# A change to a kernel

A Trainium2 kernel in raw Bass. Each change is traced through the code before it is run; then its result is given, and at the end why.

## The inputs

From the reference program:

~~~python
kernel_name = 'mk_audio_tower_d2_tok_audfeat512_r4_ba1c73'
~~~

The reference program's inputs, by name, type and shape:

~~~text
x: float32 [32, 750, 64]
L0_tok_W: float32 [1024, 128]
L0_tok_b: float32 [128]
L0_tok_gamma: float32 [128]
L0_tok_beta: float32 [128]
L0_attn_A_log: float32 [128, 16]
L0_attn_ln_gamma: float32 [128]
L0_attn_ln_beta: float32 [128]
L0_attn_delta_W: float32 [128, 1]
L0_attn_delta_b: float32 [1]
L0_attn_B_W: float32 [128, 2048]
L0_attn_B_b: float32 [2048]
L0_attn_C_W: float32 [128, 2048]
L0_attn_C_b: float32 [2048]
L0_attn_D_W: float32 [128, 128]
L0_attn_D_b: float32 [128]
L0_attn_D_scale: float32 [128]
L0_attn_key_W: float32 [128, 64]
L0_attn_key_b: float32 [64]
L0_attn_recall_W: float32 [64, 128]
L0_attn_recall_b: float32 [128]
L0_attn_gate_W: float32 [128, 1]
L0_attn_gate_b: float32 [1]
L0_attn_M: float32 [64, 64]
L0_ffn_w_gating: float32 [128, 6]
L0_ffn_gamma: float32 [128]
L0_ffn_w1: float32 [6, 128, 512]
L0_ffn_w2: float32 [6, 512, 128]
L1_attn_qkv_w: float32 [384, 128]
L1_attn_qkv_b: float32 [384]
L1_attn_rpb: float32 [16, 13]
L1_attn_proj_w: float32 [128, 128]
L1_attn_proj_b: float32 [128]
L1_ffn_router_w: float32 [11, 128]
L1_ffn_W1: float32 [6, 128, 341]
L1_ffn_b1: float32 [6, 341]
L1_ffn_W2: float32 [6, 341, 128]
L1_ffn_b2: float32 [6, 128]
~~~

## The kernel

This version passes the check below. Parts that the changes do not touch are left out, as marked.

~~~python
import math
from contextlib import ExitStack
import concourse.bass as bass
from concourse import mybir
def audio_tower(nc, t, out):
    f32 = mybir.dt.float32
    f32r = mybir.dt.float32r
    ALU = mybir.AluOpType
    ACT = mybir.ActivationFunctionType
    AX = mybir.AxisListType.X
    B, L, D = out.shape
    CB = 4
    NCH = B // CB
    NP = NCH // 2
    CT = CB * L
    TOK = B * L
# ... lines 17 to 44 left out
    names = [("tok_b", 1), ("ln_gamma", 1), ("ln_beta", 1), ("D_b", 1), ("D_scale", 1),
# ... lines 46 to 52 left out
    with ctx:
        def sb(name, shape, dt=f32):
            return ctx.enter_context(nc.sbuf_tensor("s_" + name, shape, dt))
        def sem(name):
            return ctx.enter_context(nc.semaphore(name))
        xfm = sb("xfm", [128, TOK])
        xnfm = sb("xnfm", [128, TOK])
# ... lines 60 to 74 left out
        rstd, rstd2 = rs2[:, :, 0], rs2[:, :, 1]
# ... lines 76 to 80 left out
        xs = sb("xs", [L, 2, CB, D])
# ... lines 82 to 114 left out
        def bank(b, parts=128, n=CT):
            return psum[0:parts, b, 0:n]
# ... lines 117 to 139 left out
                 else self.eng.wait_ge(self.sem, self.base + self.n))
            def loop(self, trips, per):
                start = self.base + self.n
                with self.eng.Fori(0, trips) as i:
                    self.base, self.n = start + i * per, 0
                    yield i
                    assert self.n == per, (self.n, per)
                self.base, self.n = start + trips * per, 0
        def stage_end(eng, k):
            eng.drain().then_inc(stage_done, 1)
            eng.wait_ge(stage_done, 4 * (k - 4))
        def fm(tile, c):
            return tile[:, bass.ds(c * CT, CT)]
        def seqs(tile, c):
            return tile[:, bass.ds(c * CB, CB), :]
        def col(name, k=0):
            return cols[:, at[name] + k:at[name] + k + 1]
        class Norm:
            def __init__(self, tag, n, second=False):
                self.n = n
                self.var_ready = sem(tag + "_var_ready")
                self.rstd_ready = sem(tag + "_rstd_ready")
                self.xs_ready = sem(tag + "_xs_ready")
                if second:
                    self.xs1_ready = sem(tag + "_xs1_ready")
                self.xT_ready = sem(tag + "_xT_ready")
                self.xT_free = sem(tag + "_xT_free")
        def norm_stats(dve, nm, step, src, u, two=False):
            for j in range(CB):
                step.add(dve.bn_stats(stat[:, u, j, :], src[:, j, :]))
            step.wait(True)
            for j in range(CB):
                ins = dve.bn_aggr(mv[:, u, j, :], stat[:, u, j, :])
            if two:
                step.add(ins)
                step.wait(True)
                var = mv[:, u, :, 1]
                step.add(dve.tensor_scalar(pa2[:, u, 0, :], var, EPS, None, ALU.add))
                step.add(dve.tensor_scalar(pa2[:, u, 1, :], var, 1.0 + EPS, EPS * EPS, ALU.mult, ALU.add))
                step.wait()
                step.add(dve.reciprocal(inv2[:, :], pa2[:, u, 0, :]))
                step.wait()
                ins = dve.tensor_tensor(pa2[:, u, 1, :], pa2[:, u, 1, :], inv2[:, :], ALU.mult)
            ins.then_inc(nm.var_ready, 1)
        def norm_pool(pool, nm, step, u, c, ready, two):
            if two:
                wait_apart(pool, nm.xs1_ready, c + 1)
                last = pool.tensor_tensor(rs2[:, u], pa2[:, u], mhalf2[:, :, :], ALU.pow)
            else:
                step.add(pool.tensor_scalar(pa[:, u, :], mv[:, u, :, 1], 1.0, EPS, ALU.mult, ALU.add))
                step.wait()
                last = pool.tensor_tensor(rstd[:, u, :], pa[:, u, :], mhalf, ALU.pow)
            last.then_inc(ready, 1)
        def norm_apply(dve, nm, u, c, two=False):
            dve.wait_ge(nm.xT_ready, nm.n * (c + 1))
            if two:
                dve.wait_ge(nm.xs1_ready, c + 1)
            for j in range(CB):
                ins = dve.tensor_scalar(xs[:, u, j, :], H[:, bass.ds(c * CB + j, 1), :].rearrange("p a d -> p (a d)"),
                                        mv[:, u, j, 0:1], rstd[:, u, j:j + 1], ALU.subtract, ALU.mult)
            ins.then_inc(nm.xs_ready, 1)
        def norm_second(act, nm, u, c, keep=None):
            wait_apart(act, nm.xs_ready, c + 1)
            if keep is None:
                wait_apart(act, nm.xT_ready, nm.n * (c + 1))
            for j in range(CB):
                dst = xs1[:, u, j, :]
                if keep is not None:
                    dst = keep[:, bass.ds(c * CB + j, 1), :].rearrange("p a d -> p (a d)")
                ins = act.activation(dst, xs[:, u, j, :], ACT.Identity, scale=rstd2[:, u, j:j + 1], bias=0.0)
            ins.then_inc(nm.xs1_ready, 1)
        def norm_transposes(pe, nm, u, c, banks):
            for w in range(nm.n):
                if w:
                    pe.wait_ge(nm.xs1_ready, c + 3)
                else:
                    pe.wait_ge(nm.xs_ready, c + 1)
                pe.wait_ge(nm.xT_free, nm.n * c + w + 1)
                b = banks[w if nm.n == 2 else u]
                for j in range(CB):
                    ins = pe.transpose(psum[:, b, j * L:(j + 1) * L], (xs1 if w else xs)[:, u, j, :], ident[0:L, 0:L])
                ins.then_inc(nm.xT_ready, 1)
        def norm_copies(act, nm, u, c, banks, scale=None, bias=None, dst=xfm, hi=None):
            for w in range(nm.n):
                wait_apart(act, nm.xT_ready, 2 * nm.n + nm.n * c + w + 1)
                b = banks[w if nm.n == 2 else u]
                if w == 0:
                    if nm.n == 1 and hi is not None:
                        ins = act.activation(fm(hi, u), bank(b), ACT.Copy)
                    else:
                        ins = act.activation(dst[:, u] if dst is lgx else fm(dst, c), bank(b), ACT.Copy)
                else:
                    act.activation(fm(hi, c), bank(b), ACT.Identity, scale=scale, bias=bias)
                    ins = act.activation(fm(xnfm, c), bank(b), ACT.Identity, scale=scale, bias=bias)
                ins.then_inc(nm.xT_free, 1)
        fresh()
        w_emb = take(4, 2, D)
        xg = take(2, 4, CB * G)
        y_fm = take(2, CT)
        yn = take(2, CB, D, parts=L)
        xs1 = take(2, CB, D, parts=L)
        fill_done = sem("fill_done")
        nA = Norm("a", 2, True)
        nA0 = sem("a_var0_ready"), sem("a_rstd0_ready")
        stat0 = take(2, CB, 6, parts=L)
        mv0 = take(2, CB, 2, parts=L)
        rstd0 = take(2, CB, parts=L)
        pa0 = take(2, CB, parts=L)
        nm0 = take(2, CB, parts=L)
        nmr0 = take(2, CB, parts=L)
        xg_ready = [sem("xg_ready0"), sem("xg_ready1")]
        part_ready = [sem("part_ready%d" % j) for j in range(4)]
        A_ready = sem("A_ready")
        y_mm = sem("y_mm")
        y_fm_ready = sem("y_fm_ready")
        yT_ready = sem("yT_ready")
        yT_free = sem("yT_free")
        fresh()
        bufB = take(2, TOK)
        bufC = take(2, TOK)
        th = take(2, TOK)
        ea = take(TOK)
        ra = take(2, TOK)
        dl = take(1 + TOK)
        wBC = sb("wBC", [128, 2, 2, D])
        NPAIR = NS // 2
        split_hi = sb("split_hi", [128, NT1 * D], f32r)
        split_lo = sb("split_lo", [128, NT1 * D], f32r)
        w_hi, w_lo = (x[:, 0:8 * D].rearrange("p (s u k d) -> p s u k d", s=2, u=2, k=2) for x in (split_hi, split_lo))
        v1_hi, v1_lo = (x[:, :].rearrange("p (n f) -> p n f", n=NT1) for x in (split_hi, split_lo))
        xn_hi = sb("xn_hi", [128, TOK], f32r)
        xn_lo = sb("xn_lo", [128, TOK], f32r)
        w_hi_ready, w_split, x_split = sem("w_hi_ready"), sem("w_split"), sem("x_split")
        part = sb("part", [128, 2, NH])
        mean = sb("mean", [128, 2])
        skip_b = sb("skip_b", [128, 1])
        delta_mm, delta_act, delta_read = sem("delta_mm"), sem("delta_act"), sem("delta_read")
        wBC_ready = sem("wBC_ready")
        bc_mm = sem("bc_mm")
        bc_free = sem("bc_free")
        Y_zero, Y_added = sem("Y_zero"), sem("Y_added")
        th_ready, ea_ready, ra_ready = sem("th_ready"), sem("ea_ready"), sem("ra_ready")
        th_free, ea_free, ra_free = sem("th_free"), sem("ea_free"), sem("ra_free")
        mean_ready = sem("mean_ready")
        prod_ready = sem("prod_ready")
        skip_mm = sem("skip_mm")
        last_read, y_summed = sem("last_read"), sem("y_summed")
        fresh()
        Y = xnfm
        sig = take(2, CT)
        cF = take(2, CT)
        lgx = take(2, CT)
        lg = take(B, NE, parts=L)
        nC = Norm("c", 1, True)
        hm_mm = sem("hm_mm")
        sig_ready = sem("sig_ready")
        hm_free = sem("hm_free")
        cF_ready = sem("cF_ready")
        cT_ready = sem("cT_ready")
        cT_free = sem("cT_free")
        lg_mm, lg_free = sem("lg_mm"), sem("lg_free")
        BP = 2 * CB
        ex = take(B, NE, parts=L)
        cand = take(B, NE, parts=L)
        r1 = take(B, parts=L)
        r2 = take(B, parts=L)
        r3 = take(B, parts=L)
        r4 = take(B, parts=L)
        prio = sb("prio", [128, 16])
        rt_a, rt_b = sem("rt_a"), sem("rt_b")
        ohE = take(NP, NE, BP, parts=L)
        ohS = take(NE, BP, parts=L)
        cum = take(NP, NE, BP, parts=L)
        rank = take(NE, BP, parts=L)
        rest = take(NE, BP, parts=L)
        before = take(L, parts=L)
        ones = take(L, parts=L)
        sign = take(NE, parts=L)
        first_n = take(NE, parts=L)
        token = take(B, XD - D, parts=L)
        thr = take(NE, NTHR, parts=1)
        tile_no = take(NTILE, parts=1)
        tile_at = take(NTILE, NE, parts=1)
        tile_rest = take(NTILE, parts=1)
        over = take(NE, NTHR, parts=1)
        n_tiles = take(NE, parts=1)
        n_listed = take(NE, parts=1)
# ... lines 327 to 397 left out
        P_hi, P_lo = (x[0:OH, 2 * CT:4 * CT].rearrange("p (u t) -> p u t", u=2) for x in (xn_hi, xn_lo))
        spread_r = xn_hi[0:OH, 4 * CT:4 * CT + K * D].rearrange("p (o d) -> p o d", o=K)
# ... lines 400 to 412 left out
        fh = xnfm[:, :].rearrange("p (e j t) -> p e j t", e=4, j=FT)
# ... lines 414 to 418 left out
        def product_slot(c, o):
            if o == 0:
                return pv[:, c % 2]
            return xnfm[:, o * CT:(o + 1) * CT] if c == 0 else pv_t[:, o % 2]
# ... lines 423 to 585 left out
        def _(pool):
# ... lines 587 to 601 left out
            def rstd_stream(c):
                pool.wait_ge(nA.var_ready, c + 1)
                norm_pool(pool, nA, step, c % 2, c, nA.rstd_ready, True)
            def split_x(c):
                pool.wait_ge(nA.xT_free, 2 + 2 * c + 2)
                pool.tensor_tensor(fm(xn_lo, c), fm(xnfm, c), fm(xn_hi, c).bitcast(f32), ALU.subtract)\
# ... lines 608 to 646 left out
            for i in range(NP):
                pool.wait_ge(nC.xs1_ready, 2 + 2 * i + 2)
# ... lines 649 to 696 left out
            def projection_bias(c):
                pool.wait_ge(nE.xs_ready, c + 1)
# ... lines 699 to 712 left out
            step.wait()
            for c in range(NCH + 2):
                add_expert(c - 3, NE)
                if 2 <= c <= NCH:
                    projection_bias(c - 1)
                if c + 1 < NCH:
                    rstd_e(c + 1)
                if c == 0:
                    projection_bias(0)
                add_expert(c - 2, 1)
                if 1 <= c <= NCH:
                    rstd_f(c - 1)
                add_expert(c - 2, 2)
                add_expert(c - 2, 3)
                add_expert(c - 2, 4)
                add_expert(c - 2, 5)
                if c < NCH:
                    weighted_sum(c, lambda: second_share(c - 1) if c else None)
                elif c == NCH:
                    second_share(c - 1)
            stage_end(pool, 5)
        @block.scalar
        def _(act):
            for j in range(4):
                act.dma_start(w_emb[:, j], t["w_emb"][:, j]).then_inc(part_ready[j], 16)
            act.preload_act_table_set("natural_log_exp_and_others")
            act.wait_ge(cols_ready, 16)
            act.activation(A_pos[:, :], cols[:, at["A_log"]:at["A_log"] + NS], ACT.Exp).then_inc(prep_act, 1)
            act.sem_inc(y_fm_ready, 2)
            act.sem_inc(nA.xT_free, 2)
            def load_table(func, k):
                act.activation(unused[:, k:k + 1], ident[:, 0:1], func)
            def bias_copy(c):
                u = c % 2
                act.wait_ge(y_mm, c + 3)
                act.wait_ge(yT_ready, c + 1)
                act.activation(y_fm[:, u], bank(u), ACT.Identity, bias=col("tok_b"), scale=1.0)\
                    .then_inc(y_fm_ready, 1)
            def embed_norm(c):
                u = c % 2
                act.wait_ge(nA0[1], c + 1)
                if c >= 2:
                    act.wait_ge(nA.var_ready, c - 1)
                for j in range(CB):
                    ins = act.activation(yn[:, u, j, :], bank_tm(2 + u)[:, j, :], ACT.Identity,
                                         scale=rstd0[:, u, j:j + 1], bias=nmr0[:, u, j:j + 1])
                ins.then_inc(yT_free, 1)
            def softplus(c):
                d = dl[:, 1 + c * CT:1 + c * CT + CT]
                act.wait_ge(delta_read, 2 + c + 1)
                act.activation(d, d, ACT.Exp).then_inc(delta_act, 1)
                act.wait_ge(delta_act, 2 * c + 1)
                act.activation(d, d, ACT.Ln, bias=1.0, scale=1.0).then_inc(delta_act, 1)
            def weights_hi(i, s):
                act.wait_ge(wBC_ready, 16 * i + 16)
                act.activation(w_hi[:, s], wBC[:, :, :, :], ACT.Copy).then_inc(w_hi_ready, 1)
            def first_minus(lo, hi):
                a, b = lo * CT, hi * CT
                act.wait_ge(delta_act, 2 * hi)
                return act.activation(ea[:, a:b], dl[:, 1 + a:1 + b], ACT.Exp, scale=A_neg[:, 0:1])
            def first_plus(lo, hi):
                a, b = lo * CT, hi * CT
                act.wait_ge(delta_act, 2 * hi)
                return act.activation(ra[:, 0, a:b], dl[:, a:b], ACT.Exp, scale=A_pos[:, 0:1])
            act.sem_inc(nA.xs1_ready, 2)
            bias_copy(0)
            for c in range(NCH + 2):
                if c == NCH - 1:
                    act.wait_ge(A_ready, 1)
                    first_minus(0, NP)
# ... lines 783 to 794 stand in the diff
                if c == 1:
                    weights_hi(0, 0)
                if c == NCH + 1:
                    first_minus(NP, NCH - 1)
            act.sem_inc(bc_free, NH)
            softplus(NCH - 1)
            first_minus(NCH - 1, NCH).then_inc(ea_ready, 1)
            load_table(ACT.Tanh, 0)
            def tanh(n, u):
                wait_apart(act, th_free, n + 1)
                act.activation(th[:, u], dl[:, 1:1 + TOK], ACT.Tanh, scale=A_half[:, bass.ds(n, 1)])\
                    .then_inc(th_ready, 1)
            def exp_minus(n):
                wait_apart(act, ea_free, n + 1)
                act.activation(ea, dl[:, 1:1 + TOK], ACT.Exp, scale=A_neg[:, bass.ds(n, 1)])\
                    .then_inc(ea_ready, 1)
            def exp_plus(n, u):
                wait_apart(act, ra_free, n + 1)
                act.activation(ra[:, u], dl[:, 0:TOK], ACT.Exp, scale=A_pos[:, bass.ds(n, 1)])\
                    .then_inc(ra_ready, 1)
            def decays(i):
                tanh(i * 2, 0)
                exp_minus(i * 2)
                exp_plus(i * 2, 0)
                tanh(i * 2 + 1, 1)
                exp_plus(i * 2 + 1, 1)
                exp_minus(i * 2 + 1)
            def group(tile, u, h):
                return tile[:, u, h * HB * CT:(h + 1) * HB * CT].rearrange("p (s n) -> p s n", s=HB)
            def mean_of(n, u):
                wait_apart(act, bc_free, NH + (n * 2 + 1) * NH)
                act.activation(part[:, u], part[:, u], ACT.Identity, scale=1.0 / TOK,
                               accum_out=mean[:, u:u + 1]).then_inc(mean_ready, 1)
            def silus(i, us=(0, 1), first=False):
                for u in us:
                    n = i * 2 + u
                    act.wait_ge(prod_ready, n + 1)
                    for h in range(NH):
                        wait_apart(act, bc_mm, n * 2 * NH + h + 1)
                        act.activation(group(bufB, u, h), psum[:, h * HB:(h + 1) * HB, 0:CT], ACT.Silu,
                                       bias=cols[:, bass.ds(n + at["B_b"], 1)], scale=1.0,
                                       accum_out=part[:, u, h:h + 1]).then_inc(bc_free, 1)
                    if not first:
                        act.wait_ge(Y_added, 16 * n - 16)
                    for h in range(NH):
                        wait_apart(act, bc_mm, n * 2 * NH + NH + h + 1)
                        act.activation(group(bufC, u, h), psum[:, h * HB:(h + 1) * HB, 0:CT], ACT.Silu,
                                       bias=cols[:, bass.ds(n + at["C_b"], 1)], scale=1.0).then_inc(bc_free, 1)
                        if h == 0:
                            mean_of(n, u)
            act.wait_ge(delta_act, 2 * NCH)
            tanh(0, 0)
            first_plus(NP, NCH).then_inc(ra_ready, 1)
            silus(0, (0,), True)
            exp_plus(1, 1)
            tanh(1, 1)
            exp_minus(1)
            weights_hi(1, 1)
            silus(0, (1,), True)
            with act.Fori(0, NPAIR // 2 - 1) as i:
                for s in range(2):
                    decays(i * 2 + s + 1)
                    weights_hi(i * 2 + s + 2, s)
                    silus(i * 2 + s + 1)
            decays(NPAIR - 1)
            silus(NPAIR - 1)
            load_table(ACT.Sigmoid, 0)
            for h in range(NH):
                act.wait_ge(skip_mm, h + 1)
                act.activation(Y[:, h * HB * CT:(h + 1) * HB * CT].rearrange("p (s n) -> p s n", s=HB),
                               psum[:, h * HB:(h + 1) * HB, 0:CT], ACT.Identity, bias=skip_b[:, 0:1], scale=1.0)\
                    .then_inc(y_summed, 1)
            act.sem_inc(nC.xT_free, 2)
            def gate_of(c):
                act.wait_ge(hm_mm, c + 1)
                act.wait_ge(hm_free, c + 1)
                act.activation(sig[:, c % 2], bank(2 + c % 2), ACT.Sigmoid, bias=col("gate_b"), scale=1.0)\
# ... lines 872 to 877 left out
            act.sem_inc(nC.xs1_ready, 2)
# ... lines 879 to 891 left out
            act.mul(qb, col("qkv_b"), SCALE).then_inc(qb_ready, 1)
            act.wait_ge(qb_ready, 1)
            act.sem_inc(nE.xT_free, 2)
# ... lines 895 to 916 left out
            def normed_e(c):
                u = 1 - c % 2
                act.wait_ge(nE.rstd_ready, c + 1)
                act.wait_ge(nE.xT_ready, c + 1)
                for j in range(CB):
                    ins = act.activation(xs[:, u, j, :], H[:, c * CB + j, :], ACT.Identity,
                                         scale=rstd[:, u, j:j + 1], bias=nmr[:, u, j:j + 1])
                ins.then_inc(nE.xs_ready, 1)
# ... lines 925 to 931 left out
            act.sem_inc(nF.xT_free, 2)
            act.sem_inc(f_free, 2)
            def gelus(f, lo, hi):
                if not 0 <= f < NCH:
                    return
                for layer, e, j in FFN[lo:hi]:
                    if layer == 1:
                        i = tile_no1(f, e, j)
                        if j == 0:
                            if e == NE:
                                last_read = (f - 1) * NU + NE + 1
                            elif e < 2:
                                last_read = (f - 1) * NU + e + 5
                            elif e < 4:
# ... lines 946 to 951 left out
                        act.activation(fr[:, j] if e == NE else fh[:, e % 4, j], bank(i % 2), ACT.Gelu,
                                       bias=b1r[:, j:j + 1] if e == NE else col("b1", 2 * e + j), scale=1.0)\
                            .then_inc(f_free, 1)
            def rest_out(f):
# ... lines 956 to 960 left out
                act.activation(ftmp[:, g % 3], bank((2, 4)[g % 2]), ACT.Copy).then_inc(fr_out, 1)
            def qkv_out(c):
                for k, b in enumerate(qkv_banks(c)):
                    act.wait_ge(qkv_mm, c * 3 + k + 1)
                    act.activation(qkv[:, c % 2, k], bank(b), ACT.Identity,
                                   bias=qb if k == 0 else col("qkv_b", k),
                                   scale=SCALE if k == 0 else 1.0).then_inc(qkv_ready, 1)
            def scores_out(c):
                act.wait_ge(S_mm, 4 * (c + 1))
                act.activation(S_fm, bank(3, OH), ACT.Identity, bias=col("rpb_mid")[0:OH], scale=1.0).then_inc(S_ready, 1)
# ... lines 971 to 977 left out
            def normed_f(c):
                u = c % 2
                act.wait_ge(nF.rstd_ready, c + 1)
                act.wait_ge(nF.xT_ready, c + 1)
                for j in range(CB):
                    ins = act.activation(xs[:, u, j, :], H[:, c * CB + j, :], ACT.Identity,
                                         scale=rstd[:, u, j:j + 1], bias=nmr[:, u, j:j + 1])
                ins.then_inc(nF.xs_ready, 1)
            def shares_out(c):
                act.wait_ge(PT_ready, c + 1)
                act.activation(P_hi[:, c % 2], bank(3, OH), ACT.Copy).then_inc(P_hi_ready, 1)
# ... lines 989 to 1006 left out
            for c in range(1, NCH + 2):
# ... lines 1008 to 1016 left out
                if c <= NCH:
                    normed_f(c - 1)
                    norm_copies(act, nF, (c - 1) % 2, c - 1, (5, 5), hi=xn_hi)
# ... lines 1020 to 1022 left out
                if c == 1:
                    normed_e(2)
                if c >= NCH:
                    rest_out(c - 2)
                gelus(c - 1, 0, 6)
                if c < NCH:
                    rest_out(c - 2)
                gelus(c - 1, 6, 12)
                if c + 1 < NCH:
                    norm_copies(act, nE, c % 2, c + 1, (7, 7))
                gelus(c - 1, 12, 14)
            stage_end(act, 5)
        @block.vector
        def _(dve):
            step = Tally(dve, dve_step)
            dve.wait_ge(wload, N_PREP)
            dve.wait_ge(cols_ready, 16)
            step.add(dve.tensor_tensor(w_D[:, :], wprep[:, 0, :], rows[:, 3, :], ALU.mult))
            step.add(dve.tensor_tensor(skip_b[:, 0:1], col("D_b"), col("D_scale"), ALU.mult))
            dve.wait_ge(prep_act, 1)
            step.add(dve.tensor_scalar(A_c[:, :], A_pos[:, :], 1e-4, None, ALU.is_gt))
            step.wait()
            step.add(dve.scalar_tensor_tensor(A_inj[:, :], A_pos[:, :], -1e-12, A_c[:, :], ALU.add, ALU.mult))
            step.wait()
            step.add(dve.tensor_scalar(A_inj[:, :], A_inj[:, :], 1e-12, None, ALU.add))
            step.wait()
            step.add(dve.tensor_scalar(A_half[:, :], A_inj[:, :], 0.5, None, ALU.mult))
            step.add(dve.tensor_scalar(A_neg[:, :], A_inj[:, :], -1.0, None, ALU.mult))
            step.add(dve.reciprocal(A_c[:, :], A_inj[:, :]))
            step.wait()
            dve.tensor_scalar(A_c[:, :], A_c[:, :], 0.5, None, ALU.mult).then_inc(A_ready, 1)
            def row(k):
                return rows[0:L, k:k + 1, :].to_broadcast([L, CB, D])
            def embed_stats(c):
                u = c % 2
                dve.wait_ge(yT_ready, c + 3)
                for j in range(CB):
                    step.add(dve.bn_stats(stat0[:, u, j, :], bank_tm(2 + u)[:, j, :]))
            def embed_moments(c):
                u = c % 2
                for j in range(CB):
                    ins = dve.bn_aggr(mv0[:, u, j, :], stat0[:, u, j, :])
                ins.then_inc(nA0[0], 1)
            def scale_row(c):
                dve.wait_ge(yT_free, 2 + c + 1)
                step.add(dve.tensor_tensor(yn[:, c % 2], yn[:, c % 2], row(0), ALU.mult))
            def shift_row(c):
                step.add(dve.tensor_tensor(seqs(H, c), yn[:, c % 2], row(1), ALU.add))
            def stream_stats(c):
                u = c % 2
                for j in range(CB):
                    step.add(dve.bn_stats(stat[:, u, j, :], seqs(H, c)[:, j, :]))
            def stream_moments(c):
                u = c % 2
                for j in range(CB):
                    ins = dve.bn_aggr(mv[:, u, j, :], stat[:, u, j, :])
                step.add(ins)
                step.wait()
                var = mv[:, u, :, 1]
                step.add(dve.tensor_scalar(pa2[:, u, 0, :], var, EPS, None, ALU.add))
                step.add(dve.tensor_scalar(pa2[:, u, 1, :], var, 1.0 + EPS, EPS * EPS, ALU.mult, ALU.add))
                step.wait()
                step.add(dve.reciprocal(inv2[:, :], pa2[:, u, 0, :]))
                step.wait()
                dve.tensor_tensor(pa2[:, u, 1, :], pa2[:, u, 1, :], inv2[:, :], ALU.mult).then_inc(nA.var_ready, 1)
            def stream_norm(c):
                dve.wait_ge(nA.rstd_ready, c + 1)
                norm_apply(dve, nA, c % 2, c, True)
            DELTA_CAP = math.log(math.expm1(0.5))
            def weights_lo(i, s):
# ... lines 1093 to 1098 stand in the diff
                                  ALU.add, ALU.min).then_inc(delta_read, 1)
            def memory_weight():
                dve.wait_ge(prep_mm, 1)
                dve.tensor_copy(MR[:, :], psum[0:64, 7, 0:D]).then_inc(prep_cp, 1)
            def memory_bias():
                dve.wait_ge(prep_mm, 2)
                step.add(dve.tensor_copy(w_mem[:, :], psum[:, 7, 0:D]))
                dve.tensor_tensor(mem_b[:, :], psum[:, 7, D:D + 1], col("recall_b"), ALU.add).then_inc(prep_read, 1)
            dve.memset(dl[:, 0:1], 0.0)
            for c in range(NCH + 3):
                if c < NCH:
                    embed_stats(c)
                    if c:
                        scale_row(c - 1)
                    step.wait()
                    embed_moments(c)
                if c == NCH:
                    scale_row(c - 1)
                    step.wait()
                    shift_row(c - 1)
                    step.wait()
                    stream_stats(c - 1)
                    step.wait()
# ... lines 1122 to 1131 stand in the diff
                    step.wait()
                    stream_moments(c - 1)
                if c == 1:
                    memory_weight()
                if c == 2:
                    memory_bias()
                if c == 3:
                    weights_lo(0, 0)
            dve.sem_inc(th_free, 2)
            dve.sem_inc(ea_free, 1)
            dve.sem_inc(ra_free, 2)
            dve.sem_inc(prod_ready, 2)
            def injection(n, u):
                dve.wait_ge(th_ready, n + 1)
                dve.wait_ge(ea_ready, n + 1)
                dve.scalar_tensor_tensor(th[:, u], ea, 1.0, th[:, u], ALU.add, ALU.mult).then_inc(ea_free, 1)
            def decay(n, u):
                dve.wait_ge(ra_ready, n + 1)
                step.add(dve.tensor_scalar(ra[:, u], ra[:, u], 1e6, None, ALU.min))
                step.wait()
                step.add(dve.memset(ra[:, u, 0:TOK:L], 0.0))
            def drive(n, u):
                dve.wait_ge(ea_free, n + 2)
                dve.wait_ge(mean_ready, n + 1)
                dve.scalar_tensor_tensor(bufB[:, u], bufB[:, u], mean[:, u:u + 1], th[:, u],
                                         ALU.subtract, ALU.mult).then_inc(th_free, 1)
            def recur(n, u):
                step.wait()
                dve.wait_ge(th_free, 2 + n + 1)
                dve.tensor_tensor_scan(bufB[:, u], ra[:, u], bufB[:, u], 0.0, ALU.mult, ALU.add).then_inc(ra_free, 1)
            def read_out(n, u):
                dve.wait_ge(ra_free, 2 + n + 1)
                dve.wait_ge(bc_free, NH + (n * 2 + 2) * NH)
                dve.scalar_tensor_tensor(bufC[:, u], bufB[:, u], A_c[:, bass.ds(n, 1)], bufC[:, u],
                                         ALU.mult, ALU.mult).then_inc(prod_ready, 1)
            def last_read_out():
                n = NS - 1
                dve.wait_ge(ra_free, 2 + n + 1)
                dve.wait_ge(bc_free, NH + (n * 2 + 2) * NH)
                for h in range(NH):
                    a, b = h * HB * CT, (h + 1) * HB * CT
                    dve.scalar_tensor_tensor(bufC[:, 1, a:b], bufB[:, 1, a:b], A_c[:, n:n + 1], bufC[:, 1, a:b],
                                             ALU.mult, ALU.mult).then_inc(last_read, 1)
            def pair(i, s, more=True, weights=True):
                n = i * 2
                drive(n, 0)
                recur(n, 0)
                if weights:
                    weights_lo(i + 1, s)
                read_out(n, 0)
                drive(n + 1, 1)
                recur(n + 1, 1)
                if more:
                    injection(n + 2, 0)
                    decay(n + 2, 0)
                    read_out(n + 1, 1)
                else:
                    last_read_out()
                if more:
                    injection(n + 3, 1)
                    decay(n + 3, 1)
            injection(0, 0)
            decay(0, 0)
            drive(0, 0)
            recur(0, 0)
            read_out(0, 0)
            decay(1, 1)
            injection(1, 1)
            weights_lo(1, 1)
            drive(1, 1)
# ... lines 1202 to 1216 left out
            def memory_read(c):
# ... lines 1218 to 1222 left out
                step.add(dve.scalar_tensor_tensor(cF[:, u], bank(u), mem_b[:, 0:1], sig[:, u], ALU.add, ALU.mult))
                step.wait()
                dve.sem_inc(hm_free, 1)
                dve.tensor_tensor(cF[:, u], cF[:, u], fm(Y, c), ALU.add).then_inc(cF_ready, 1)
# ... lines 1227 to 1387 left out
            def tile_in(t, u):
# ... lines 1389 to 1391 left out
                dve.tensor_scalar(xeT[:, u], psum[:, u, 0:TS], col("ffn_gamma"), None, ALU.mult).then_inc(xeT_ready, 1)
# ... lines 1393 to 1457 left out
            def weigh_expert(f, e):
# ... lines 1459 to 1465 left out
                dve.scalar_tensor_tensor(ftmp[:, g % 3].rearrange("p (j l) -> p j l", j=CB),
                                         bank((2, 4)[g % 2]).rearrange("p (j l) -> p j l", j=CB),
# ... lines 1468 to 1525 left out
            def split_stream(c):
                dve.wait_ge(nF.xT_free, c + 3)
                dve.tensor_tensor(fm(xn_lo, c % 2), bank(5), fm(xn_hi, c % 2).bitcast(f32), ALU.subtract)\
                    .then_inc(xf_split, 1)
            def stream_sums(c):
                dve.tensor_reduce(srep, bank(5).rearrange("p (b l) -> p b l", b=CB), AX, ALU.add)\
                    .then_inc(srep_ready, 1)
            def shares_rest(c):
                dve.wait_ge(P_hi_ready, c + 1)
                dve.tensor_tensor(P_lo[:, c % 2], bank(3, OH), P_hi[:, c % 2].bitcast(f32), ALU.subtract)\
# ... lines 1536 to 1573 left out
            def offset(c, o):
# ... lines 1575 to 1577 left out
                for dst, a, b in windowed(c % 2, o, bank(6 + o % 2), 2, product_slot(c, o)):
# ... lines 1579 to 1596 left out
                weigh_expert(f - 1, 1)
                if 0 <= f - 1 and not att:
                    weigh_rest(f - 1, 0)
                    weigh_rest(f - 1, 1)
                if 2 <= c and c + 1 < NCH:
                    first_experts(c + 1)
                if 2 <= c < NCH:
                    score_products(c)
                store_chunk(c - 3)
                if tail:
                    residual_stats(f)
                if att:
                    weigh_rest(f - 1, 0)
                weigh_expert(f - 1, 2)
                if att:
                    scores_less_max(c)
                weigh_expert(f - 1, 3)
                if att:
                    shares(c)
                weigh_expert(f - 1, 4)
                if tail:
                    split_stream(f)
                if att:
                    shares_rest(c)
                weigh_expert(f - 1, 5)
                for o in range(K):
                    if att:
                        offset(c, o)
                    if o == 0:
                        if tail:
                            stream_sums(f)
                    if o == 1 and att:
                        weigh_rest(f - 1, 1)
                    if o == 1 and tail:
                        router_largest(f)
                    if o == 2 and tail:
                        router_rest(f)
                    if o == 3:
                        if tail:
                            router_second(f)
                    if o == 4 and tail:
                        router_weights(f)
            store_last()
            stage_end(dve, 5)
        @block.tensor
        def _(pe):
            pe.sem_inc(y_mm, 2)
            pe.sem_inc(yT_ready, 2)
            pe.sem_inc(nA.xT_ready, 4)
            pe.sem_inc(yT_free, 2)
            def embed(c, lo, hi):
                u = c % 2
                if lo == 0:
                    pe.wait_ge(y_fm_ready, c + 1)
                    if c:
                        pe.wait_ge(xg_ready[u], 16 * (c // 2 + u))
                x4 = xg[:, u].rearrange("p j (b g) -> p j b g", b=CB)
                for n in range(lo, hi):
                    j, h = n // 2, n % 2
                    if c == 0 and h == 0:
                        pe.wait_ge(part_ready[j], 32)
                    ins = pe.matmul(bank(u).rearrange("p (b l) -> p b l", b=CB), w_emb[:, j, h, :],
                                    x4[:, j, :, h:h + L], start=(n == 0), stop=(n == 7))
                if hi == 8:
                    ins.then_inc(y_mm, 1)
            def to_tm(c):
                u = c % 2
                pe.wait_ge(y_fm_ready, c + 3)
                pe.wait_ge(yT_free, c + 1)
                for j in range(CB):
# ... lines 1667 to 1673 stand in the diff
                for u in range(2):
                    norm_transposes(pe, nm, u, i * 2 + u, banks)
            def keep_busy_1(n):
                for _ in range(n):
                    pe.matmul(bank(1), wprep[:, 1, :], fm(xnfm, 0), start=True, stop=True)
            pe.sem_inc(delta_read, 2)
            embed(0, 0, 8)
            embed(1, 0, 3)
            pe.wait_ge(ident_ready, 16)
            for c in range(NCH + 3):
                if c < NCH:
                    to_tm(c)
                if c == 1:
                    pe.wait_ge(wload, N_PREP)
                    pe.matmul(psum[0:64, 7, 0:D], wprep[0:64, 4, 0:64], wprep[0:64, 5, :], start=True, stop=True)\
                        .then_inc(prep_mm, 1)
                if c == 2:
                    pe.wait_ge(prep_cp, 1)
                    pe.matmul(psum[:, 7, 0:D], wprep[0:64, 3, :], MR[:, :], start=True, stop=True)
                    pe.matmul(psum[:, 7, D:D + 1], MR[:, :], keyb[:, :], start=True, stop=True).then_inc(prep_mm, 1)
                if c + 1 < NCH:
                    embed(c + 1, 3, 5)
                if c == 4:
                    pe.wait_ge(prep_read, 1)
                if c >= NCH - 1:
                    keep_busy_1(1 if c == NCH - 1 else 2)
                if c >= 3:
                    delta(c - 3)
                if c + 1 < NCH:
                    embed(c + 1, 5, 8)
                if c + 2 < NCH:
                    embed(c + 2, 0, 1)
                if NCH - 1 <= c < NCH + 2:
                    keep_busy_1(2)
                if 0 <= c - 2 < NCH:
                    norm_transposes(pe, nA, c % 2, c - 2, (4, 5))
                if c + 2 < NCH:
                    embed(c + 2, 1, 3)
            def states(i, s, first=False):
                for u in range(2):
                    n = i * 2 + u
                    if u == 0:
                        pe.wait_ge(w_split, i + 1)
                    for k in range(2):
                        for h in range(NH):
                            if first and u == 0 and k == 0 and h == NH - 1:
                                pe.wait_ge(delta_read, 2 + NCH)
                            pe.wait_ge(bc_free, n * 2 * NH + k * NH + h + 1)
                            for c in range(h * HB, (h + 1) * HB):
                                a, b = c * CT, (c + 1) * CT
                                pe.matmul(bank(c), w_hi[:, s, u, k, :], xn_lo[:, a:b], start=True, stop=False)
                                pe.matmul(bank(c), w_lo[:, s, u, k, :], xn_hi[:, a:b], start=False, stop=False)
                                ins = pe.matmul(bank(c), w_hi[:, s, u, k, :], xn_hi[:, a:b], start=False, stop=True)
                            ins.then_inc(bc_mm, 1)
            pe.wait_ge(x_split, NCH)
            states(0, 0, True)
            states(1, 1)
            with pe.Fori(1, NPAIR // 2) as i:
                states(i * 2, 0)
                states(i * 2 + 1, 1)
            pe.wait_ge(bc_free, NH + 2 * NH * NS)
            for c in range(NCH):
                pe.matmul(bank(c), w_D[:, :], xfm[:, c * CT:(c + 1) * CT], start=True, stop=False)
            pe.wait_ge(Y_added, 16 * (NS - 2))
            for c in range(NCH):
                pe.matmul(bank(c), ident[:, :], fm(Y, c), start=False, stop=False)
            pe.wait_ge(prod_ready, NS + 1)
            for c in range(NCH):
                pe.matmul(bank(c), ident[:, :], bufC[:, 0, c * CT:(c + 1) * CT], start=False, stop=False)
            for h in range(NH):
                pe.wait_ge(last_read, h + 1)
                for c in range(h * HB, (h + 1) * HB):
                    ins = pe.matmul(bank(c), ident[:, :], bufC[:, 1, c * CT:(c + 1) * CT], start=False, stop=True)
                ins.then_inc(skip_mm, 1)
            pe.sem_inc(cT_ready, 2)
            pe.sem_inc(nC.xT_ready, 2)
            def read_memory(c):
# ... lines 1751 to 1757 left out
                pe.matmul(bank(u), w_mem[:, :], fm(Y, c), start=True, stop=True)
                pe.matmul(bank(2 + u), wprep[:, 2, :], fm(Y, c), start=True, stop=True).then_inc(hm_mm, 1)
# ... lines 1760 to 1768 left out
            def logits(c):
                pe.wait_ge(nC.xT_free, 2 + c + 1)
# ... lines 1771 to 1801 left out
            def keep_busy_3(n):
                for _ in range(n):
                    pe.matmul(bank(1), w_mem[:, :], fm(Y, 0), start=True, stop=True)
# ... lines 1805 to 1878 left out
            def keep_busy(n, cols=CT):
                for _ in range(n):
                    pe.matmul(bank(2)[:, 0:cols], w_proj, w_qkv.rearrange("p k d -> p (k d)")[:, 0:cols],
                              start=True, stop=True)
            pe.sem_inc(nF.xT_ready, 2)
            def ffn(f, lo, hi):
                if not 0 <= f < NCH:
                    return
                for layer, e, j in FFN[lo:hi]:
                    n = FT * e + j
                    if layer == 1:
# ... lines 1890 to 1893 left out
                        o = bank(i % 2)
                        pe.matmul(o, v1_hi[:, n], fm(xn_lo, f % 2), start=True, stop=False)
                        pe.matmul(o, v1_lo[:, n], fm(xn_hi, f % 2), start=False, stop=False)
                        pe.matmul(o, v1_hi[:, n], fm(xn_hi, f % 2), start=False, stop=True).then_inc(f_mm, 1)
                    else:
# ... lines 1899 to 1907 left out
                        ins = pe.matmul(bank((2, 4)[g % 2]), v2[:, n], fr[:, j] if e == NE else fh[:, e % 4, j],
# ... lines 1909 to 1932 left out
            def qkv_of(c):
                pe.wait_ge(nE.xT_free, c + 3)
                if c > 1:
                    pe.wait_ge(pb_free, c * K)
                for k, b in enumerate(qkv_banks(c)):
                    pe.matmul(bank(b), w_qkv[:, k, :], fm(xfm, c), start=True, stop=True).then_inc(qkv_mm, 1)
# ... lines 1939 to 1976 left out
            def spread_out(c, o):
# ... lines 1978 to 1983 left out
                elif o == 1:
# ... lines 1985 to 1988 left out
                pe.matmul(bank(6 + o % 2), spread_r[:, o, :], P_lo[:, c % 2], start=True, stop=False)
                pe.matmul(bank(6 + o % 2), spread_r[:, o, :], P_hi[:, c % 2], start=False, stop=True).then_inc(pb_mm, 1)
# ... lines 1991 to 1999 left out
            pe.sem_inc(nE.xT_ready, 2)
# ... lines 2001 to 2020 left out
            for c in range(1, NCH + 2):
# ... lines 2022 to 2048 left out
                for o in range(K):
# ... lines 2050 to 2056 left out
                    elif 1 <= o <= 3:
                        ffn(f, 2 * o - 2, 2 * o)
                    elif o == 4:
                        ffn(f - 1, 30, NF)
                    elif o == 5:
                        ffn(f, 6, 8)
                    elif o == 6:
# ... lines 2064 to 2077 left out
def kernel(**inp):
# ... lines 2079 to 2084 left out
    G, D, CB, NS, NE, K, HEADS = L + 1, 128, 4, 16, 6, 7, 16
# ... lines 2086 to 2113 left out
    TOK = B * L
# ... lines 2115 to 2197 left out
~~~

## The check

Each version is built for the chip and then run in the instruction-level simulator with its race detector on. The run must end, and the outputs must be finite and agree with the reference within bounds. A version can fail by a data race, a semaphore race, a deadlock, NaN or inf, wrong values, a read of memory that it has not written, or a refusal by the build. The simulator fills memory that was never written with NaN and refuses most reads of bytes that still belong to an earlier tile.

## Change 1, to the kernel above

~~~diff
--- before.py
+++ after.py
@@ -783,12 +783,12 @@
                     embed_norm(c)
                 if c == NCH:
                     first_plus(0, NP)
-                if c >= 2:
+                if 2 <= c <= NCH:
                     norm_second(act, nA, c % 2, c - 2)
                 if c < NCH - 1:
                     embed_norm(c)
                     bias_copy(c + 1)
-                if c >= 2:
+                if 2 <= c <= NCH:
                     norm_copies(act, nA, c % 2, c - 2, (4, 5), col("ln_gamma"), col("ln_beta"), hi=xn_hi)
                 if c >= 3:
                     softplus(c - 3)
@@ -1093,6 +1093,21 @@
                 dve.wait_ge(w_hi_ready, i + 1)
                 dve.tensor_tensor(w_lo[:, s], wBC[:, :, :, :], w_hi[:, s].bitcast(f32), ALU.subtract)\
                     .then_inc(w_split, 1)
+            def second_last():
+                c, u = NCH - 1, (NCH - 1) % 2
+                dve.wait_ge(nA.xs_ready, c + 1)
+                dve.wait_ge(nA.xT_ready, 2 * (c + 1))
+                for j in range(CB):
+                    ins = dve.tensor_scalar(xs1[:, u, j, :], xs[:, u, j, :], rstd2[:, u, j:j + 1], None, ALU.mult)
+                ins.then_inc(nA.xs1_ready, 1)
+            def copies_last():
+                c = NCH - 1
+                dve.wait_ge(nA.xT_ready, 4 + 2 * c + 2)
+                dve.tensor_scalar(fm(xnfm, c), bank(5), col("ln_gamma"), col("ln_beta"), ALU.mult, ALU.add)\
+                    .then_inc(nA.xT_free, 1)
+                dve.tensor_copy(fm(xfm, c), bank(4))
+                dve.tensor_scalar(fm(xn_hi, c), bank(5), col("ln_gamma"), col("ln_beta"), ALU.mult, ALU.add)\
+                    .then_inc(nA.xT_free, 1)
             def delta_arg(c):
                 dve.wait_ge(delta_mm, c + 1)
                 dve.tensor_scalar(dl[:, c * CT + 1:c * CT + 1 + CT], bank(6 + c % 2), col("delta_b"), DELTA_CAP,
@@ -1122,10 +1137,14 @@
                     stream_moments(c - 1)
                 if 0 <= c - 2 < NCH:
                     stream_norm(c - 2)
+                if c == NCH + 1:
+                    second_last()
                 if 1 <= c < NCH:
                     shift_row(c - 1)
                 if c >= 3:
                     delta_arg(c - 3)
+                if c == NCH + 1:
+                    copies_last()
                 if 1 <= c < NCH:
                     step.wait()
                     stream_stats(c - 1)
@@ -1667,7 +1686,7 @@
                     ins = pe.transpose(bank_tm(2 + u)[:, j, :], y_fm[:, u, j * L:(j + 1) * L], ident[:, :])
                 ins.then_inc(yT_ready, 1)
             def delta(c):
-                pe.wait_ge(nA.xT_free, 2 + 2 * c + 2)
+                pe.wait_ge(nA.xT_free, 2 + 2 * c + (2 if c + 1 < NCH else 1))
                 pe.wait_ge(delta_read, c + 1)
                 pe.matmul(bank(6 + c % 2), wprep[:, 1, :], fm(xnfm, c), start=True, stop=True).then_inc(delta_mm, 1)
             def to_fm(nm, i, banks):
~~~

### Trace

1. The diff, hunk by hunk.
 - Scalar loop: `norm_second` and `norm_copies` now run only for `2 <= c <= NCH`, so chunk NCH-1 leaves this engine. This touches `xs1`, `xfm`, `xnfm`, `xn_hi`, banks 4 and 5, `nA.xs1_ready` and `nA.xT_free`.
 - Vector helpers: `second_last` writes `xs1[:, u]` and increments `xs1_ready`. `copies_last` reads banks 4 and 5, writes the `xnfm`, `xfm` and `xn_hi` chunks and increments `xT_free` twice.
 - Vector loop: both helpers are called at c = NCH+1, on either side of `delta_arg(NCH-2)`.
 - Tensor engine: the last `delta` waits for one `xT_free` count fewer.

2. Symbols are made concrete with NCH = 8, chosen as an example; the last chunk is then 7. `xs1_ready` starts with `act.sem_inc(nA.xs1_ready, 2)`. Each chunk adds one, so it is 2 + k after k chunks. `xT_free` starts at 2 and gains 2 per chunk. `xT_ready` starts at 4 (`pe.sem_inc(nA.xT_ready, 4)`) and gains 2 per chunk.

3. The scalar hunk. The scalar engine now raises `xs1_ready` for chunks 0..6, reaching 9, and `xT_free` for chunks 0..6, reaching 16. The Vector engine supplies `xs1_ready` 9 to 10 and `xT_free` 16 to 18. Totals are unchanged, so no wait is starved by the count. Each of these semaphores now has two producing engines, so the order of their increments needs checking.

4. `xT_free`: can the Vector increments come before the scalar ones? `copies_last` has `dve.wait_ge(nA.xT_ready, 4 + 2 * c + 2)`, which is 20 for c = 7, so both transpose groups of chunk 7 are finished. The second of those groups waited `pe.wait_ge(nm.xT_free, nm.n * c + w + 1)` = 14 + 1 + 1 = 16. That is all seven scalar chunks plus the initial 2. The Vector increments therefore follow every scalar one, and 17 and 18 have a single source each.

5. `delta(7)` waits 2 + 14 + 1 = 17, the first Vector increment, attached to the instruction that writes `xnfm` chunk 7. The matmul reads only `wprep` and `fm(xnfm, c)`. The lower count fits the reordered writes. `split_x(7)` waits 18, the `xn_hi` write. That instruction follows the `xfm` copy on the Vector queue, whose order the Trainium skill gives as strict FIFO. `states` begins behind `pe.wait_ge(x_split, NCH)`, so banks 4 and 5 are not overwritten while `copies_last` reads them. This edge closes.

6. Operand legality. `copies_last` takes one PSUM tensor per instruction plus [128, 1] column scalars, and writes SBUF. `second_last` reads `xs`, with `rstd2` as a per-partition scalar. Writing `xn_hi` in f32r from the Vector engine is a cast-like elementwise output, as `w_lo` already is. No objection appears in the printed lines.

7. `second_last`, operands first. `xs_ready >= 8` covers all of the Vector engine's own `xs` writes. `rstd2` was covered by `dve.wait_ge(nA.rstd_ready, c + 1)` in `stream_norm(7)`. For `xs1[:, 1]`, `xT_ready >= 2 * 8 = 16` = 4 + 12 means the transposes of chunks 0..5 are done, including chunk 5, the previous user of slot 1. Data in this slot is safe.

8. `xs1_ready`: is the Vector increment for chunk 7 ordered after the scalar increment for chunk 6? The waits before `second_last` are:
 - `norm_apply(7)`: `dve.wait_ge(nm.xs1_ready, c + 1)` = 8 = 2 + 6, so chunks 0..5 only.
 - `xT_ready >= 16`: chunks 0..5 only.
 - `rstd_ready >= 8`: the pool waited for `var_ready` (from Vector) and, in `norm_pool`, `xs1_ready` at c + 1 = 8, again chunks 0..5.
 - `xs_ready >= 8`: Vector's own increments.
 - From the previous trip, c = 8: `delta_arg(5)` needs `delta_mm >= 6`, hence `xT_free` 2 + 10 + 2 = 14, the scalar copies of chunk 5. Those are issued in scalar trip c = 7, before `norm_second(6)` in trip c = 8.
 None of these requires `norm_second(6)` to be complete. `delta_arg(6)`, which would require chunk 6's copies, is placed after `second_last` in the same trip.

9. What does that let happen? Scalar trip c = 8 runs `first_plus(0, NP)` and then `norm_second(6)`, while Vector proceeds to `stream_norm(7)` and `second_last` on the counts above. If Vector is first, `xs1_ready` goes from 8 to 9 through chunk 7. The Tensor wait for chunk 6, `pe.wait_ge(nm.xs1_ready, c + 3)` = 9, is then met by the wrong increment. PE would transpose `xs1[:, 0]` before the scalar engine has filled it for chunk 6. If scalar is first, the wait means what was intended. Before the change both increments came from the scalar queue in order, so 9 could only mean chunk 6.

10. Could the hidden pool lines close it? The pool's loop order between `rstd_stream` and `split_x` is left out. Only a `split_x(6)` placed before `rstd_stream(7)` would supply the missing edge; no printed line shows this. The printed waits of `rstd_stream` and `norm_pool` supply none.

11. Deadlock: Vector's `delta_arg(6)` needs `delta(6)`, which PE issues in trip c = 9 before `norm_transposes(7)`. It needs scalar copies of chunk 6, which wait on PE's trip 8. `copies_last` then waits for the chunk 7 transposes, which need `xs_ready` and `xs1_ready`, both issued earlier by Vector. There is no cycle.

12. Weighing. Counts, operands, slots, banks and the `xT_free` handover close. The `xs1_ready` handover does not: two engines increment it with no ordering between chunk 6 (scalar) and chunk 7 (Vector), and PE's wait for 9 can be met by either. A stale read of `xs1` is possible only on the bad timing; the ambiguous wait exists on every schedule. The forecast is a semaphore race on `a_xs1_ready`.

Verdict before the run: it fails with a semaphore race (chance of passing: 10 in 100).

### Result

The version failed with a semaphore race.

~~~text
SemaphoreRace: DVE (I-3291) increments semaphore 115:a_xs1_ready from 9 to 10 and is not ordered after PE (I-5482)'s wait for it >= 9, which can be met by Activation (I-1635) (incremented it to 9) and also by this update: on hardware the wait may pass after either.
~~~

## Trying a fix

Steps 8 and 9 found it: DVE's raise of `a_xs1_ready` from 9 to 10 is `second_last`, Activation's raise to 9 is `norm_second(6)`, and PE's wait for 9 is the second transpose group of chunk 6. `second_last` must follow Activation's raise, so it waits for `c + 2` = 9.

~~~diff
--- before.py
+++ after.py
@@ -1096,4 +1096,5 @@
             def second_last():
                 c, u = NCH - 1, (NCH - 1) % 2
+                dve.wait_ge(nA.xs1_ready, c + 2)
                 dve.wait_ge(nA.xs_ready, c + 1)
                 dve.wait_ge(nA.xT_ready, 2 * (c + 1))
~~~

Only Activation can raise the count to 9 before the Vector engine passes the new wait, so the raise to 10 is ordered after every increment that PE's wait counts. No deadlock is expected: `norm_second(6)` needs `xs_ready` 7 and `xT_ready` 14, both supplied without `second_last`. The `xT_free` handover is already ordered through the chunk 7 transposes. The remaining risk is a fault in left-out lines or in the new Vector copies that this race hid. Chance of passing: 88 in 100.

The patched version passed the check.

The run confirms that the wait for 9 closes the race; the patched version was not run on a chip. It cures the fault, keeps the change, and gives up only the overlap of `second_last` with `norm_second(6)`. By the printed waits, calling `second_last` after `delta_arg(6)` would also give the order (not run): `delta_arg(6)` needs the scalar copies of chunk 6, which come after both `norm_second(6)` and PE's wait for 9.

## Why change 1 failed

For a wait for at least a count, an increment that it did not count is safe when ordered after the wait, or after the increments that the wait counted. It races when ordered after neither and the wait can be met also by it.

Before the change, the scalar queue gave the second order. It also gave the first: `norm_copies` of chunk 6 ran before `norm_second` of chunk 7, and its wait for `xT_ready` at 4 + 12 + 2 = 18 needs PE's chunk 6 transposes.

A chip could be harmed (not run): the Trainium skill's overview says engines synchronise only through semaphores, and PE could transpose `xs1[:, 0]` before chunk 6 is written.

The trace in hindsight. Step 8 decided it, and it holds: the printed waits ahead of `second_last` reach chunk 5 only, and `delta_arg(6)` comes too late. Step 9 gave the exchange of 8 to 9; the reported run took the other order, with the scalar engine first, which agrees with step 12: the missing order is a fault even when the timing is good.

Step 8's list omits the `yT_free` wait in `scale_row(7)`, but that leads to `embed_norm(7)`, before `norm_second(6)`, so the result stands. Step 10 left open a hidden pool order; the message settles that no such edge exists. Step 5 leaned on Vector queue order for the bank 4 read; the patched version keeps those lines and passes the simulator, which says nothing about the chip.

To carry over. When an increment of a counted semaphore moves to another engine, check against each wait for a lower count that the increment is ordered after that wait, or after the increments which that wait counted; matching totals do not show this.
